# A change to a kernel

A Trainium2 kernel in raw Bass for eight cores. Each change is traced through the code before it is run; then its result is given, and at the end why.

## The inputs

From the reference program:

~~~python
kernel_name = 'mk_prb_d1_jaxref_1024_2b498a'
def setup_inputs(seed: int = 0):
    np.random.seed(seed)
    _w = jnp.asarray
    def _L0_attn_setup():
        import jax, jax.numpy as jnp
        import numpy as np
        B, S, D_IN, D_OUT = (4, 2048, 1024, 1024)
        key = jax.random.key(seed)
        ks = jax.random.split(key, 7)
        return {'X': jax.random.normal(ks[0], (B, S, D_IN), dtype=jnp.float32), 'Wq': jax.random.normal(ks[1], (D_IN, D_OUT), dtype=jnp.float32) * (1.0 / np.sqrt(D_IN)), 'bq': jax.random.normal(ks[2], (D_OUT,), dtype=jnp.float32) * 0.02, 'Wk': jax.random.normal(ks[3], (D_IN, D_OUT), dtype=jnp.float32) * (1.0 / np.sqrt(D_IN)), 'bk': jax.random.normal(ks[4], (D_OUT,), dtype=jnp.float32) * 0.02, 'Wv': jax.random.normal(ks[5], (D_IN, D_OUT), dtype=jnp.float32) * (1.0 / np.sqrt(D_IN)), 'bv': jax.random.normal(ks[6], (D_OUT,), dtype=jnp.float32) * 0.02}
    _L0_attn_in = _L0_attn_setup()
    def _L0_ffn_setup():
        import jax, jax.numpy as jnp
        import numpy as np
        EMB = 1024
        FF = 4 * EMB
        def _ternary(w):
            scale = jnp.maximum(jnp.mean(jnp.abs(w)), 1e-08)
            w_t = jnp.clip(jnp.round(w / scale), -1.0, 1.0)
            return w + jax.lax.stop_gradient(w_t - w)
        key = jax.random.key(seed)
        kx, k1, k2, kb1, kb2 = jax.random.split(key, 5)
        x = jax.random.normal(kx, (4, 2048, EMB), dtype=jnp.float32)
        lim1 = 1.0 / np.sqrt(EMB)
        lim2 = 1.0 / np.sqrt(FF)
        W1 = jax.random.uniform(k1, (FF, EMB), jnp.float32, -lim1, lim1)
        b1 = jax.random.uniform(kb1, (FF,), jnp.float32, -lim1, lim1)
        W2 = jax.random.uniform(k2, (EMB, FF), jnp.float32, -lim2, lim2)
        b2 = jax.random.uniform(kb2, (EMB,), jnp.float32, -lim2, lim2)
        return {'x': x, 'W1': W1, 'b1': b1, 'W2': W2, 'b2': b2}
    _L0_ffn_in = _L0_ffn_setup()
    _d = {
        "L0_attn_X": _L0_attn_in["X"],
        "L0_attn_Wq": _L0_attn_in["Wq"],
        "L0_attn_bq": _L0_attn_in["bq"],
        "L0_attn_Wk": _L0_attn_in["Wk"],
        "L0_attn_bk": _L0_attn_in["bk"],
        "L0_attn_Wv": _L0_attn_in["Wv"],
        "L0_attn_bv": _L0_attn_in["bv"],
        "L0_ffn_W1": _L0_ffn_in["W1"],
        "L0_ffn_b1": _L0_ffn_in["b1"],
        "L0_ffn_W2": _L0_ffn_in["W2"],
        "L0_ffn_b2": _L0_ffn_in["b2"],
    }
    _x0 = _d["L0_attn_X"]
    _d["L0_attn_X"] = jax.random.normal(jax.random.fold_in(jax.random.key(seed), 1), (16, 4096, 1024), dtype=_x0.dtype)
    del _x0
    return _d
~~~

## The kernel

This version passes the check below.

~~~python
import numpy as np
import ml_dtypes
from contextlib import ExitStack
import concourse.bass as bass
import concourse.mybir as mybir
from concourse.bass_utils import run_bass_kernel_spmd
F32 = mybir.dt.float32
BF16 = mybir.dt.bfloat16
F16 = mybir.dt.float16
FP8 = mybir.dt.float8e4
AF = mybir.ActivationFunctionType
ALU = mybir.AluOpType
AX = mybir.AxisListType
D = 1024
FF = 4096
NJ = 8
NFT = 32
INV = 1.0 / 32.0
G = 8
NZ = 10
RING = (6, 7, 0, 1, 2, 3)
class Steps:
    def __init__(self, eng, sem):
        self.eng = eng
        self.sem = sem
        self.n = 0
    def mark(self, ins):
        ins.then_inc(self.sem, 1)
        self.n += 1
    def settle(self):
        self.eng.wait_ge(self.sem, self.n)
def build_program(nc, B, SEQ):
    NG = B * G
    NT = 4 * NG
    ROWS = B * SEQ
    assert SEQ == G * 512 and B == 2
    x_h = nc.dram_tensor("x", [ROWS, D], F32, kind="ExternalInput")
    wqt_h = nc.dram_tensor("wqt", [D, D], F32, kind="ExternalInput")
    wkt_h = nc.dram_tensor("wkt", [D, D], F32, kind="ExternalInput")
    wv_h = nc.dram_tensor("wv", [D, D], F32, kind="ExternalInput")
    w1t_h = nc.dram_tensor("w1t", [D, FF], F32, kind="ExternalInput")
    w2t_h = nc.dram_tensor("w2t", [FF, D], F32, kind="ExternalInput")
    bq_h = nc.dram_tensor("bq_l", [128, 8], F32, kind="ExternalInput")
    bk_h = nc.dram_tensor("bk_l", [128, 8], F32, kind="ExternalInput")
    b1_h = nc.dram_tensor("b1_l", [128, 32], F32, kind="ExternalInput")
    bv_h = nc.dram_tensor("bv_r", [1, D], F32, kind="ExternalInput")
    b2_h = nc.dram_tensor("b2_r", [1, D], F32, kind="ExternalInput")
    id_h = nc.dram_tensor("ident", [128, 128], BF16, kind="ExternalInput")
    mask_h = nc.dram_tensor("maskneg", [128, 128], BF16, kind="ExternalInput")
    nmi_h = nc.dram_tensor("nm_init", [128, 32 * NZ], F32, kind="ExternalInput")
    zi_h = nc.dram_tensor("z_init", [128, 32 * NZ], F32, kind="ExternalInput")
    out_h = nc.dram_tensor("out", [ROWS, D], F32, kind="ExternalOutput")
    xs_h = nc.dram_tensor("xs", [NG * 128, 4096], BF16, kind="Internal")
    ctx = ExitStack()
    def sb(name, shape, dt):
        return ctx.enter_context(nc.sbuf_tensor(name, shape, dt))
    def sem(name):
        return ctx.enter_context(nc.semaphore(name))
    xnt = sb("xnt", [128, G * 4096], BF16)
    w1s = sb("w1s", [128, NJ * FF], FP8)
    w2s = sb("w2s", [128, NFT * D], FP8)
    r1 = sb("r1", [128, 16384], BF16)
    r2 = sb("r2", [128, 9216], F32)
    r3 = sb("r3", [128, 2304], F32)
    b1l = sb("b1l", [128, 32], F32)
    bql = sb("bql", [128, 8], F32)
    bkl = sb("bkl", [128, 8], F32)
    bqb = sb("bqb", [128, 8], BF16)
    csb = sb("csb", [128, 8], F32)
    kap = sb("kap", [128, 1], F32)
    ident = sb("ident_sb", [128, 128], BF16)
    bst = sb("bst", [128, 4 * 12], F32)
    mv = sb("mv", [128, 4 * 2], F32)
    vpe = sb("vpe", [128, 4], F32)
    lnv = sb("lnv", [128, 4], F32)
    rstd = sb("rstd", [128, 4], F32)
    dd = sb("dd", [128, NT], F32)
    rr = sb("rr", [128, NT], F32)
    mrow = sb("mrow", [128, 32], F32)
    zrow = sb("zrow", [128, 32], F32)
    rz = sb("rz", [128, 32], F32)
    thr = sb("thr", [128, 4], F32)
    acc = sb("acc", [128, 64], F32)
    csum = sb("csum", [128, 2], F32)
    ones = sb("ones_sb", [128, 128], F32)
    wq = w1s[:, 0:16384].bitcast(BF16)
    wk = w1s[:, 16384:32768].bitcast(BF16)
    bkb = w2s[:, 0:2048].bitcast(BF16)
    wqf = xnt[:, 16384:32768].bitcast(F32)
    wkf = [xnt[:, 8192:16384].bitcast(F32), w2s[:, 16384:32768].bitcast(F32)]
    absb = w2s[:].bitcast(F32)
    aw = r1[:, 0:8192]
    qt = r1[:, 8192:16384]
    ht = r1[:].bitcast(F16)
    w2x = xnt[:, 8192:20480].bitcast(FP8)
    hx = xnt[:, 20480:32768].bitcast(F16)
    xld = r2[:, 0:4096]
    xnb = r2[:, 4096:6144].bitcast(BF16)
    stg = r2[:, 6144:9216]
    xo = r2[:, 0:5120]
    wv = r2[:, 5120:9216].bitcast(BF16)
    wbk = r3[:, 0:1024]
    junk = r3[:, 1024:1536].bitcast(BF16)
    nm = r3[:, 1536:1536 + 32 * NZ]
    zc = r3[:, 1856:1856 + 32 * NZ]
    maskneg = r3[:, 2176:2240].bitcast(BF16)
    bvb = r3[:, 0:1024]
    b2b = r3[:, 1024:2048]
    ps = ctx.enter_context(nc.psum_tensor("ps", [128, 8 * 512], F32))
    def bank(b, w=512):
        return ps[:, b * 512:b * 512 + w]
    def bank16(b):
        return ps[:, b * 512:(b + 1) * 512].bitcast(BF16)
    d_c = sem("d_c")
    d_b = sem("d_b")
    d_wq = [sem(f"d_wq{i}") for i in range(8)]
    d_wk = [sem(f"d_wk{i}") for i in range(16)]
    d_x = [sem(f"d_x{i}") for i in range(8)]
    d_abs = [sem(f"d_abs{i}") for i in range(6)]
    d_stg = [sem(f"d_stg{i}") for i in range(3)]
    d_xs = sem("d_xs")
    d_ini = [sem("d_ini0"), sem("d_ini1")]
    d_wv = sem("d_wv")
    d_bb = sem("d_bb")
    d_xr = [sem(f"d_xr{i}") for i in range(2)]
    d_xo = [sem(f"d_xo{i}") for i in range(5)]
    d_out = [sem(f"d_out{i}") for i in range(5)]
    pe_t = sem("pe_t")
    pe_b = sem("pe_b")
    pe_a = sem("pe_a")
    pe_c = sem("pe_c")
    pe_q = sem("pe_q")
    pe_s = sem("pe_s")
    pe_r = sem("pe_r")
    pe_h = sem("pe_h")
    pe_v = sem("pe_v")
    pe_o = sem("pe_o")
    a_own = sem("a_own")
    a_wq = sem("a_wq")
    a_xt = sem("a_xt")
    a_rs = sem("a_rs")
    a_a = sem("a_a")
    a_c = sem("a_c")
    a_q = sem("a_q")
    a_e = sem("a_e")
    a_abs = sem("a_abs")
    a_f = sem("a_f")
    a_h = sem("a_h")
    v_own = sem("v_own")
    v_bk = sem("v_bk")
    v_var = sem("v_var")
    v_xn = sem("v_xn")
    v_wk = sem("v_wk")
    v_kap = sem("v_kap")
    v_wbk = sem("v_wbk")
    v_dot = sem("v_dot")
    v_a = sem("v_a")
    v_mx = sem("v_mx")
    v_cs = sem("v_cs")
    v_thr = sem("v_thr")
    v_w = sem("v_w")
    v_m = sem("v_m")
    v_fin = sem("v_fin")
    v_v = sem("v_v")
    v_o = sem("v_o")
    v_hx = sem("v_hx")
    v_w2 = sem("v_w2")
    p_add = sem("p_add")
    def tb(n):
        b, g = divmod(n, G)
        return b * 4 * 36 + 2 * g * (g + 1)
    def terms(n):
        return 4 * (n % G) + 4
    def q_after(n):
        if n == G - 1:
            return [G, G + 1]
        return [n + 2] if n != G - 2 and n + 2 < NG else []
    takers = [("q", n, e) for n in range(2) for e in range(8)]
    for n in range(NG):
        takers += [("s", n, k) for k in range(terms(n))]
        takers += [("q", m, e) for m in q_after(n) for e in range(8)]
    turn = {t: i for i, t in enumerate(takers)}
    def ring(kind, n, k):
        return RING[turn[kind, n, k] % 6]
    def some(places, count):
        return [places[i * len(places) // count] for i in range(count)]
    abs_at = {}
    for first, last, base in ((0, 5, 0), (5, 8, 32)):
        free = [t for t in takers if (t[0] == "s" and first <= t[1] < last and t[2] >= 4)
                or (t[0] == "q" and first + 2 <= t[1] < min(last + 1, G) and t[2] % 2 == 1)]
        for i, t in enumerate(some(free[:-3], 32)):
            abs_at.setdefault(t, []).append(base + i)
    tern_at = {}
    free = [t for t in takers if t[0] == "s" and t[2] % 2 == 1 and
            (t[1] in (5, 6) or t[1] == 7 and t[2] > 16 or 11 <= t[1] < 15 or t[1] == 15 and t[2] < 28)]
    for i, t in enumerate(some(free, 64)):
        tern_at.setdefault(t, []).append(i)
    stats_at, norm_at = {}, {}
    for m in range(2, NG):
        for i in range(4):
            if m == G + 1:
                stats_at["s", G - 1, 4 + 2 * i] = 4 * m + i
                norm_at["s", G - 1, 12 + i] = 4 * m + i
            else:
                stats_at["q", m - 1, i] = 4 * m + i
                norm_at["q", m - 1, (4, 5, 6, 7)[i]] = 4 * m + i
    trans_at, dot_at = {}, {}
    for m in range(2, NG):
        for i in range(4):
            if m == G:
                trans_at[G - 1, 4 + i] = 4 * m + i
                dot_at[G - 2, 2 * i] = 4 * m + i
            elif m == G + 1:
                trans_at[G - 1, 18 + i] = 4 * m + i
                dot_at[G - 1, 20 + 2 * i] = 4 * m + i
            else:
                trans_at[m - 2, i] = 4 * m + i
                dot_at[m - 2, i if m % G == 2 else 2 * i] = 4 * m + i
    A_REST = [(6, 0, 6), (7, 0, 7), (0, 1, 0), (1, 1, 1), (2, 1, 2), (3, 1, 3), (4, 1, 6), (5, 1, 7), (6, 1, 0), (7, 1, 1)]
    def w_src(k):
        if k < 32:
            j, q = divmod(k, 4)
            return w1t_h.ap()[j * 128:(j + 1) * 128, q * 1024:(q + 1) * 1024]
        return w2t_h.ap()[(k - 32) * 128:(k - 31) * 128, :]
    def w_dst(k):
        return w1s[:, k * 1024:(k + 1) * 1024] if k < 32 else w2s[:, (k - 32) * 1024:(k - 31) * 1024]
    def x_rows(q):
        return x_h.ap()[q * 128:(q + 1) * 128, :]
    def x_slot(q):
        return q % 8 if q < 24 else q % 4
    def x_use(q):
        return q // 8 + 1 if q < 24 else 3 + (q - 24) // 4 + (x_slot(q) < 4)
    def x_tile(q):
        s = x_slot(q)
        if s == 7:
            return absb[:, 1024:2048]
        o = s * 1024 if s < 4 else 6144 + (s - 4) * 1024
        return r2[:, o:o + 1024]
    order = list(range(G, NG)) + list(range(G))
    def row_tile(k):
        i, p, m = k // 4, k % 4 // 2, k % 2
        return 4 * order[i] + p + 2 * m
    def w2q(k, j):
        return w2s[:, k * 16384:(k + 1) * 16384].rearrange("p (f c) -> p f c", f=16)[:, :, j * 512:(j + 1) * 512]
    def w2sum(s):
        return w2x[:, s * 8192:(s + 1) * 8192].rearrange("p (f c) -> p f c", f=16)
    def hq(i, k):
        return ht[:, k * 8192:(k + 1) * 8192].rearrange("p (f c) -> p f c", f=16)[:, :, i * 256:(i + 1) * 256]
    def adds(m):
        return 12 * (m // 7) + (2, 4, 6, 7, 8, 10, 12)[m % 7]
    def hsum(s):
        return hx[:, s * 4096:(s + 1) * 4096].rearrange("p (f c) -> p f c", f=16)
    def sync_prog(sp):
        def load_x(n):
            for q in range(4 * n, 4 * n + 4):
                if q >= 8:
                    sp.wait_ge(v_xn, q - 8 + 1 if q < 28 else q - 4 + 1)
                sp.dma_start(x_tile(q), x_rows(q)).then_inc(d_x[x_slot(q)], 16)
        def keep(n):
            sp.wait_ge(a_xt, 4 * n + 4)
            sp.dma_start(xs_h.ap()[n * 128:(n + 1) * 128, :], xnt[:, (n % G) * 4096:(n % G + 1) * 4096]).then_inc(d_xs, 16)
        for o in range(8):
            sp.dma_start(wqf[:, o * 1024:(o + 1) * 1024], wqt_h.ap()[o * 128:(o + 1) * 128, :]).then_inc(d_wq[o], 16)
        load_x(0)
        sp.dma_start(nm, nmi_h.ap()).then_inc(d_ini[0], 16)
        sp.dma_start(zc, zi_h.ap()).then_inc(d_ini[1], 16)
        load_x(1)
        load_x(2)
        keep(0)
        keep(1)
        load_x(3)
        for n in range(NG):
            if n + 2 < G or G + 2 <= n + 2 < NG:
                keep(n + 2)
            if n == G - 1:
                sp.wait_ge(v_fin, 1)
                sp.dma_start(nm, nmi_h.ap()).then_inc(d_ini[0], 16)
                sp.dma_start(zc, zi_h.ap()).then_inc(d_ini[1], 16)
            if n + 4 < NG:
                load_x(n + 4)
        sp.wait_ge(v_xn, NT)
        sp.wait_ge(v_dot, NT)
        sp.wait_ge(pe_t, NT)
        def load_xo(k):
            sp.dma_start(xo[:, (k % 5) * 1024:(k % 5 + 1) * 1024], x_rows(row_tile(k))).then_inc(d_xo[k % 5], 16)
        for k in range(5):
            load_xo(k)
        sp.wait_ge(v_fin, 2)
        sp.dma_start(bvb, bv_h.ap().to_broadcast([128, D])).then_inc(d_bb, 16)
        sp.dma_start(b2b, b2_h.ap().to_broadcast([128, D])).then_inc(d_bb, 16)
        sp.wait_ge(d_xs, 16 * (NG - 2))
        for k in range(NT):
            q = row_tile(k)
            sp.wait_ge(v_o, 12 * (k // 2) + 11 + k % 2)
            sp.dma_start(out_h.ap()[q * 128:(q + 1) * 128, :], xo[:, (k % 5) * 1024:(k % 5 + 1) * 1024]
                         ).then_inc(d_out[k % 5], 16)
            if k % 4 == 3 and k // 4 + 2 < NG:
                i = k // 4 + 2
                sp.wait_ge(pe_v, k + 1)
                sp.dma_start(xnt[:, (i % 2) * 4096:(i % 2 + 1) * 4096], xs_h.ap()[order[i] * 128:(order[i] + 1) * 128, :]
                             ).then_inc(d_xr[i % 2], 16)
            if k + 5 < NT:
                sp.wait_ge(d_out[k % 5], 16 * (k // 5 + 1))
                load_xo(k + 5)
        for s in range(5):
            sp.wait_ge(d_out[s], 16 * ((NT - 1 - s) // 5 + 1))
    def pool_prog(gp):
        def load_abs(k):
            if k >= 6:
                gp.wait_ge(a_abs, k - 5)
            s = 2 + k % 6
            gp.dma_start(absb[:, s * 1024:(s + 1) * 1024], w_src(k)).then_inc(d_abs[k % 6], 16)
        def load_tern(k):
            if k >= 3:
                gp.wait_ge(v_w, k - 2)
            gp.dma_start(stg[:, (k % 3) * 1024:(k % 3 + 1) * 1024], w_src(k)).then_inc(d_stg[k % 3], 16)
        for dst, src in ((bql[:], bq_h.ap()), (bkl[:], bk_h.ap())):
            gp.dma_start(dst, src).then_inc(d_b, 16)
        for dst, src in ((ident[:], id_h.ap()), (b1l[:], b1_h.ap()), (maskneg, mask_h.ap())):
            gp.dma_start(dst, src).then_inc(d_c, 16)
        gp.wait_ge(v_wk, 16)
        for k in range(6):
            load_abs(k)
        for kind, n, k in takers:
            if (kind, n, k) == ("s", 5, 0):
                gp.wait_ge(v_xn, 24)
                for i in range(3):
                    load_tern(i)
            for i in abs_at.get((kind, n, k), []):
                if i + 6 < 64:
                    load_abs(i + 6)
            for i in tern_at.get((kind, n, k), []):
                if i + 3 < 64:
                    load_tern(i + 3)
        gp.wait_ge(v_w, 64)
        gp.wait_ge(pe_t, NT)
        gp.wait_ge(v_dot, NT)
        gp.dma_start(wv.rearrange("p (j c) -> p j c", j=NJ),
                     wv_h.ap().rearrange("(j p) c -> p j c", p=128)).then_inc(d_wv, 16)
        gp.wait_ge(d_bb, 32)
        gp.wait_ge(v_w2, 5)
        for k in range(NT):
            gp.wait_ge(d_xo[k % 5], 16 * (k // 5 + 1))
            xt = xo[:, (k % 5) * 1024:(k % 5 + 1) * 1024]
            gp.tensor_tensor(xt, xt, b2b, ALU.add).then_inc(p_add, 1)
    def vector_prog(v):
        own = Steps(v, v_own)
        def stats(q):
            i = q % 4
            v.wait_ge(d_x[x_slot(q)], 16 * x_use(q))
            for h in range(2):
                own.mark(v.bn_stats(bst[:, i * 12 + h * 6:i * 12 + h * 6 + 6], x_tile(q)[:, h * 512:(h + 1) * 512]))
            if i == 3:
                own.settle()
                for i in range(4):
                    own.mark(v.bn_aggr(mv[:, 2 * i:2 * i + 2], bst[:, i * 12:(i + 1) * 12]))
                own.settle()
                v.tensor_scalar(vpe[:], mv[:].rearrange("p (i k) -> p i k", k=2)[:, :, 1], 1e-5, None, ALU.add
                                ).then_inc(v_var, 1)
        def norm(q):
            i = q % 4
            v.wait_ge(a_rs, q // 4 + 1)
            if q >= 4:
                v.wait_ge(pe_t, q - 3)
                v.wait_ge(v_dot, q - 3)
            v.tensor_scalar(xnb[:, i * 1024:(i + 1) * 1024], x_tile(q), mv[:, 2 * i:2 * i + 1], rstd[:, i:i + 1],
                            ALU.subtract, ALU.mult).then_inc(v_xn, 1)
        def dot(q):
            v.wait_ge(v_xn, q + 1)
            v.wait_ge(v_dot, q)
            v.scalar_tensor_tensor(junk, xnb[:, q % 4 * 1024:(q % 4 + 1) * 1024], 1.0, wbk, ALU.bypass, ALU.mult,
                                   accum_out=dd[:, q:q + 1]).then_inc(v_dot, 1)
        def term(n, k):
            g = n % G
            c, qp = divmod(k, 4)
            w = 512 if c < g else (qp + 1) * 128
            col = (4 * g + qp) * NZ + (c if c < g else G)
            m = tb(n) + k
            v.wait_ge(pe_s, m + 1)
            v.reduce_max(nm[:, col:col + 1], bank(ring("s", n, k), w), axis=AX.X, negate=True).then_inc(v_mx, 1)
        def ternary(k):
            src = stg[:, (k % 3) * 1024:(k % 3 + 1) * 1024]
            w = k // 32
            v.wait_ge(d_stg[k % 3], 16 * (k // 3 + 1))
            own.mark(v.tensor_scalar(w_dst(k), src, thr[:, 2 * w + 1:2 * w + 2], None, ALU.is_lt,
                                 saturate=False))
            own.settle()
            v.scalar_tensor_tensor(w_dst(k), src, thr[:, 2 * w:2 * w + 1], w_dst(k), ALU.is_gt, ALU.subtract,
                                   saturate=False
                                   ).then_inc(v_w, 1)
        def weight_sum(w):
            v.wait_ge(a_abs, 32 * w + 32)
            v.reduce_sum(csum[:, w:w + 1], acc[:, 32 * w:32 * w + 32], axis=AX.X).then_inc(v_cs, 1)
        def thresholds(w):
            v.wait_ge(pe_r, w + 1)
            nw = float(FF * D)
            own.mark(v.tensor_scalar(thr[:, 2 * w:2 * w + 1], bank(4, 1), 0.5 / nw, 0.5e-8, ALU.mult, ALU.max))
            own.settle()
            v.tensor_scalar(thr[:, 2 * w + 1:2 * w + 2], thr[:, 2 * w:2 * w + 1], -1.0, None, ALU.mult).then_inc(v_thr, 1)
            v.wait_ge(v_thr, w + 1)
        def final(b):
            nm3 = nm.rearrange("p (t k) -> p t k", k=NZ)
            zc3 = zc.rearrange("p (t k) -> p t k", k=NZ)
            last = tb(b * G + G - 1) + 4 * G
            v.wait_ge(v_mx, last)
            v.wait_ge(a_e, last)
            v.wait_ge(v_dot, (b + 1) * 32)
            db = dd[:, b * 32:b * 32 + 32]
            own.mark(v.tensor_scalar(db, db, kap[:, 0:1], None, ALU.add))
            own.settle()
            own.mark(v.tensor_tensor(nm3[:, :, G + 1], nm3[:, :, G + 1], db, ALU.add))
            own.settle()
            own.mark(v.tensor_reduce(mrow[:], nm3, axis=AX.X, op=ALU.min))
            own.settle()
            v.tensor_tensor(nm3, nm3, mrow[:].unsqueeze(2).to_broadcast([128, 32, NZ]), ALU.subtract).then_inc(v_m, 1)
            v.wait_ge(a_f, b + 1)
            own.mark(v.tensor_tensor(zc, zc, nm, ALU.mult))
            own.settle()
            own.mark(v.tensor_reduce(zrow[:], zc3, axis=AX.X, op=ALU.add))
            own.settle()
            own.mark(v.reciprocal(rz[:], zrow[:]))
            own.settle()
            v.tensor_tensor(rr[:, b * 32:b * 32 + 32], zrow[:], rz[:], ALU.mult).then_inc(v_fin, 1)
        def second_half(o):
            v.wait_ge(d_wk[8 + o], 16)
            v.tensor_copy(wk[:, o * 1024 + 512:(o + 1) * 1024],
                          wkf[o // 4][:, (o % 4) * 1024 + 512:(o % 4) * 1024 + 1024]).then_inc(v_wk, 1)
        own.mark(v.memset(ones[:], 1.0))
        v.wait_ge(d_b, 32)
        own.mark(v.tensor_copy(bqb[:], bql[:]))
        v.tensor_copy(bkb.rearrange("p (o m) -> p o m", o=NJ), bkl[:].unsqueeze(2).to_broadcast([128, NJ, 128])
                      ).then_inc(v_bk, 1)
        for o in range(8):
            v.wait_ge(d_wk[o], 16)
            v.tensor_copy(wk[:, o * 1024:o * 1024 + 512], wkf[o // 4][:, (o % 4) * 1024:(o % 4) * 1024 + 512]
                          ).then_inc(v_wk, 1)
        for o in range(4):
            second_half(o)
        v.wait_ge(pe_b, 2)
        for h in range(2):
            v.tensor_scalar(wbk[:, h * 512:(h + 1) * 512], bank(6 + h), INV, None, ALU.mult).then_inc(v_wbk, 1)
        v.wait_ge(pe_a, 6)
        v.tensor_scalar(aw[:, 5 * 1024:5 * 1024 + 512], bank(5), INV, None, ALU.mult).then_inc(v_a, 1)
        for o in range(4, 8):
            second_half(o)
        for q in range(4):
            stats(q)
        for q in range(4):
            norm(q)
        v.wait_ge(v_wbk, 2)
        for q in range(4):
            dot(q)
        for q in range(4, 8):
            stats(q)
        v.wait_ge(pe_c, 2)
        v.tensor_scalar(kap[:], bank(3, 1), INV, None, ALU.mult).then_inc(v_kap, 1)
        for q in range(4, 8):
            norm(q)
        for q in range(4, 8):
            dot(q)
        v.wait_ge(d_ini[0], 16)
        v.wait_ge(v_kap, 1)
        for kind, n, k in takers:
            if kind == "s":
                if (n, k) == (G, 0):
                    v.wait_ge(d_ini[0], 32)
                term(n, k)
                if (n, k) in dot_at:
                    dot(dot_at[n, k])
            elif n in (6, G):
                if k == 0 and n == G:
                    final(0)
                if k == 1:
                    weight_sum(0 if n == 6 else 1)
                if k == 6:
                    thresholds(0 if n == 6 else 1)
            if (kind, n, k) in stats_at:
                stats(stats_at[kind, n, k])
            if (kind, n, k) in norm_at:
                norm(norm_at[kind, n, k])
            for i in tern_at.get((kind, n, k), []):
                ternary(i)
        final(1)
        v.wait_ge(pe_s, tb(NG))
        v.wait_ge(d_xs, 16 * (NG - 2))
        v.wait_ge(v_w, 64)
        for out, a, b, op in ((w2sum(1), w2q(1, 0), w2q(1, 1), ALU.add), (w2q(1, 0), w2q(1, 0), w2q(0, 0), ALU.subtract),
                              (w2sum(2), w2q(0, 0), w2q(1, 1), ALU.add), (w2sum(0), w2q(0, 0), w2q(0, 1), ALU.add),
                              (w2q(0, 1), w2q(0, 1), w2q(1, 1), ALU.subtract)):
            for f in range(0, 16, 2):
                fs = slice(f, f + 2)
                k = v.tensor_tensor(out[:, fs, :], a[:, fs, :], b[:, fs, :], op, saturate=False)
                if f < 14:
                    own.mark(k)
            k.then_inc(v_w2, 1)
        v.wait_ge(d_bb, 32)
        v.wait_ge(v_fin, 2)
        def rcol(k):
            return rr[:, row_tile(k):row_tile(k) + 1]
        def xtile(k):
            return xo[:, (k % 5) * 1024:(k % 5 + 1) * 1024]
        def bias(k):
            v.wait_ge(p_add, k + 1)
            own.mark(v.scalar_tensor_tensor(xtile(k), bvb, rcol(k), xtile(k), ALU.mult, ALU.add))
        def attention(k):
            v.wait_ge(pe_v, k + 1)
            own.settle()
            v.wait_ge(v_o, 12 * (k // 2) + 6 * (k % 2))
            v.scalar_tensor_tensor(xtile(k), ps[:, 6 * 512:8 * 512], rcol(k), xtile(k), ALU.mult, ALU.add).then_inc(v_v, 1)
            v.wait_ge(v_v, k + 1)
        def take(P, s, n, k, h, minus=False):
            m = 7 * P + s
            v.wait_ge(pe_o, m + 1)
            v.wait_ge(v_o, 12 * P + n)
            xh = xtile(k)[:, h * 512:(h + 1) * 512]
            v.tensor_tensor(xh, xh, bank(m % 4), ALU.subtract if minus else ALU.add).then_inc(v_o, 1)
        for i in range(NG):
            for u in range(0, 16, 2):
                if i == 0 and u in (8, 10):
                    bias(u // 2 - 4)
                us = slice(u, u + 2)
                v.wait_ge(a_h, i * NFT + 18 + u)
                a11, a12, a21, a22 = (hq(r, k)[:, us, :] for r in range(2) for k in range(2))
                own.mark(v.tensor_tensor(hsum(1)[:, us, :], a21, a22, ALU.add))
                own.mark(v.tensor_tensor(hsum(0)[:, us, :], a11, a22, ALU.add))
                own.mark(v.tensor_tensor(hsum(2)[:, us, :], a11, a12, ALU.add))
                own.mark(v.tensor_tensor(a21, a21, a11, ALU.subtract))
                v.tensor_tensor(a12, a12, a22, ALU.subtract).then_inc(v_hx, 1)
            for p in range(2):
                P = 2 * i + p
                k0, k1 = 2 * P, 2 * P + 1
                attention(k0)
                take(P, 0, 0, k1, 0)
                take(P, 0, 1, k0, 0)
                take(P, 1, 2, k1, 0)
                take(P, 1, 3, k1, 1, True)
                take(P, 2, 4, k1, 1)
                take(P, 2, 5, k0, 0)
                attention(k1)
                take(P, 3, 6, k1, 1)
                take(P, 4, 7, k0, 0)
                take(P, 5, 8, k0, 0, True)
                take(P, 5, 9, k0, 1)
                take(P, 6, 10, k0, 1)
                take(P, 6, 11, k1, 1)
                for k in (k0 + 2, k1 + 2):
                    if k < NT:
                        bias(k)
    def scalar_prog(a):
        own = Steps(a, a_own)
        def rstds(n):
            a.wait_ge(v_var, n + 1)
            if n >= 1:
                a.wait_ge(v_xn, 4 * n)
            own.mark(a.activation(lnv[:], vpe[:], AF.Ln))
            own.settle()
            a.activation(rstd[:], lnv[:], AF.Exp, scale=-0.5).then_inc(a_rs, 1)
        def term(n, k):
            g = n % G
            c, qp = divmod(k, 4)
            w = 512 if c < g else (qp + 1) * 128
            col = (4 * g + qp) * NZ + (c if c < g else G)
            src = bank(ring("s", n, k), w)
            a.wait_ge(v_mx, tb(n) + k + 1)
            a.activation(src, src, AF.Exp, bias=nm[:, col:col + 1], accum_out=zc[:, col:col + 1]).then_inc(a_e, 1)
        def absolute(k):
            s = 2 + k % 6
            src = absb[:, s * 1024:(s + 1) * 1024]
            a.wait_ge(d_abs[k % 6], 16 * (k // 6 + 1))
            a.activation(src, src, AF.Abs, accum_out=acc[:, k:k + 1]).then_inc(a_abs, 1)
        def query(n, e):
            a.wait_ge(pe_q, 8 * n + e + 1)
            a.activation(qt[:, (n % 2) * 4096 + e * 512:(n % 2) * 4096 + (e + 1) * 512], bank(ring("q", n, e)), AF.Identity,
                         bias=csb[:, e:e + 1]).then_inc(a_q, 1)
        def evac_t(q):
            n, i = divmod(q, 4)
            if n >= G:
                a.wait_ge(d_xs, 16 * (n - G + 1))
            elif n == 2:
                a.wait_ge(v_wk, 16)
            slot = xnt[:, (n % G) * 4096:(n % G + 1) * 4096].rearrange("p (j c) -> p j c", j=NJ)
            a.wait_ge(pe_t, q + 1)
            a.activation(slot[:, :, i * 128:(i + 1) * 128], bank16(4 + q % 2).rearrange("p (j c) -> p j c", j=NJ), AF.Copy
                         ).then_inc(a_xt, 1)
        for h in range(2):
            for o in range(8):
                a.dma_start(wkf[o // 4][:, (o % 4) * 1024 + h * 512:(o % 4) * 1024 + (h + 1) * 512],
                            wkt_h.ap()[o * 128:(o + 1) * 128, h * 512:(h + 1) * 512]).then_inc(d_wk[8 * h + o], 16)
        for o in range(8):
            a.wait_ge(d_wq[o], 16)
            a.activation(wq[:, o * 1024:(o + 1) * 1024], wqf[:, o * 1024:(o + 1) * 1024], AF.Copy).then_inc(a_wq, 1)
        for i in range(5):
            a.wait_ge(pe_a, i + 1)
            a.activation(aw[:, i * 1024:i * 1024 + 512], bank(i), AF.Copy, scale=INV).then_inc(a_a, 1)
        for i in range(10):
            if i == 6:
                rstds(0)
            dt, h, b = A_REST[i]
            a.wait_ge(pe_a, 6 + i + 1)
            a.activation(aw[:, dt * 1024 + h * 512:dt * 1024 + (h + 1) * 512], bank(b), AF.Copy, scale=INV
                         ).then_inc(a_a, 1)
        for q in range(4):
            evac_t(q)
        a.wait_ge(pe_c, 1)
        a.activation(csb[:], bank(2, 8), AF.Copy, scale=INV).then_inc(a_c, 1)
        a.wait_ge(a_c, 1)
        a.wait_ge(d_ini[1], 16)
        for kind, n, k in takers:
            if kind == "s":
                if (n, k) == (G, 0):
                    a.wait_ge(d_ini[1], 32)
                term(n, k)
                if (n, k) in trans_at:
                    evac_t(trans_at[n, k])
                if (n, k) == (G - 1, 10):
                    rstds(G + 1)
                if n % G == G - 1 and k == terms(n) - 1:
                    b = n // G
                    a.wait_ge(v_m, b + 1)
                    a.activation(nm, nm, AF.Exp, scale=-1.0).then_inc(a_f, 1)
            else:
                query(n, k)
                if n == 0:
                    if k == 0:
                        rstds(1)
                    if k >= 4:
                        evac_t(k)
                if k == 3 and n >= 1 and ("q", n, 0) in stats_at:
                    rstds(n + 1)
            for i in abs_at.get((kind, n, k), []):
                absolute(i)
        for i in range(NG):
            for f in range(NFT):
                m = i * NFT + f
                a.wait_ge(pe_h, m + 1)
                a.activation(ht[:, f * 512:(f + 1) * 512], bank(4 + f % 2), AF.Gelu, bias=b1l[:, f:f + 1]).then_inc(a_h, 1)
    def tensor_prog(t):
        def transpose(q):
            t.wait_ge(v_xn, q + 1)
            if q >= 2:
                t.wait_ge(a_xt, q - 1)
            for j in range(NJ):
                k = t.transpose(bank16(4 + q % 2)[:, j * 128:(j + 1) * 128],
                                xnb[:, q % 4 * 1024 + j * 128:q % 4 * 1024 + (j + 1) * 128], ident[:])
            k.then_inc(pe_t, 1)
        def bank_free(kind, n, k):
            i = turn[kind, n, k] - 6
            if i >= 0:
                kind, n, k = takers[i]
                if kind == "s":
                    t.wait_ge(a_e, tb(n) + k + 1)
                else:
                    t.wait_ge(a_q, 8 * n + k + 1)
        def query(n, e):
            slot = (n % G) * 4096
            b = bank(ring("q", n, e))
            t.wait_ge(a_xt, 4 * n + 4)
            bank_free("q", n, e)
            for j in range(NJ):
                k = t.matmul(b, aw[:, j * 1024 + e * 128:j * 1024 + (e + 1) * 128],
                             xnt[:, slot + j * 512:slot + (j + 1) * 512], start=j == 0, stop=j == NJ - 1)
            k.then_inc(pe_q, 1)
        def score(n, k):
            g = n % G
            c, qp = divmod(k, 4)
            w = 512 if c < g else (qp + 1) * 128
            b = bank(ring("s", n, k), w)
            t.wait_ge(a_q, 8 * n + 8)
            bank_free("s", n, k)
            for j in range(NJ):
                o = (n % 2) * 4096 + j * 512 + qp * 128
                m = t.matmul(b, qt[:, o:o + 128], xnt[:, c * 4096 + j * 512:c * 4096 + j * 512 + w],
                             start=j == 0, stop=j == NJ - 1)
                if j == 0 and c == g:
                    t.matmul(b[:, w - 128:w], ident[:], maskneg, start=False, stop=False)
            m.then_inc(pe_s, 1)
        t.wait_ge(v_bk, 1)
        for o in range(NJ):
            t.wait_ge(a_wq, o + 1)
            t.wait_ge(v_wk, o + 1)
            for h in range(2):
                k = t.matmul(bank(6 + h), bkb[:, o * 128:(o + 1) * 128], wq[:, o * 1024 + h * 512:o * 1024 + (h + 1) * 512],
                             start=o == 0, stop=o == NJ - 1)
                if o == NJ - 1:
                    k.then_inc(pe_b, 1)
            for dt in range(6):
                k = t.matmul(bank(dt), wq[:, o * 1024 + dt * 128:o * 1024 + (dt + 1) * 128], wk[:, o * 1024:o * 1024 + 512],
                             start=o == 0, stop=o == NJ - 1)
                if o == NJ - 1:
                    k.then_inc(pe_a, 1)
        for i in range(10):
            dt, h, b = A_REST[i]
            if i < 2:
                t.wait_ge(v_wbk, i + 1)
            elif i < 6:
                t.wait_ge(a_a, i - 1)
            else:
                t.wait_ge(a_a, 5 + i - 6 + 1)
            for o in range(NJ):
                if h == 1:
                    t.wait_ge(v_wk, 8 + o + 1)
                k = t.matmul(bank(b), wq[:, o * 1024 + dt * 128:o * 1024 + (dt + 1) * 128],
                             wk[:, o * 1024 + h * 512:o * 1024 + (h + 1) * 512], start=o == 0, stop=o == NJ - 1)
            k.then_inc(pe_a, 1)
        t.wait_ge(d_c, 16 * 3)
        t.wait_ge(v_a, 1)
        t.wait_ge(a_a, 5)
        for q in range(4):
            transpose(q)
        t.wait_ge(a_a, 5 + 5 + 1)
        for e in range(8):
            for o in range(NJ):
                k = t.matmul(bank(2)[:, e:e + 1], wk[:, o * 1024 + e * 128:o * 1024 + (e + 1) * 128], bqb[:, o:o + 1],
                             start=o == 0, stop=o == NJ - 1)
        k.then_inc(pe_c, 1)
        for o in range(NJ):
            k = t.matmul(bank(3, 1), bkb[:, o * 128:(o + 1) * 128], bqb[:, o:o + 1], start=o == 0, stop=o == NJ - 1)
        k.then_inc(pe_c, 1)
        t.wait_ge(a_a, 15)
        for kind, n, k in takers:
            if kind == "s":
                score(n, k)
                if (n, k) in trans_at:
                    transpose(trans_at[n, k])
            else:
                if n == 0 and k == 4:
                    t.wait_ge(a_c, 1)
                    t.wait_ge(v_kap, 1)
                query(n, k)
                if n == 0 and k >= 4:
                    transpose(k)
                if n in (6, G) and k == 4:
                    w = 0 if n == 6 else 1
                    t.wait_ge(v_cs, w + 1)
                    t.matmul(bank(4, 1), ones[:], csum[:, w:w + 1], start=True, stop=True).then_inc(pe_r, 1)
                if n in (6, G) and k == 7:
                    t.wait_ge(v_thr, 1 if n == 6 else 2)
        def values(i, k):
            r = k % 4 // 2 + 2 * (k % 2)
            slot = (i % 2) * 4096
            if k == 0:
                t.wait_ge(d_wv, 16)
            else:
                t.wait_ge(v_v, k)
            for h in range(2):
                for j in range(NJ):
                    m = t.matmul(bank(6 + h), xnt[:, slot + j * 512 + r * 128:slot + j * 512 + (r + 1) * 128],
                                 wv[:, j * 1024 + h * 512:j * 1024 + (h + 1) * 512], start=j == 0, stop=j == NJ - 1)
            m.then_inc(pe_v, 1)
        def product(P, s, a, b):
            m = 7 * P + s
            if m >= 4:
                t.wait_ge(v_o, adds(m - 4))
            r = P % 2 * 128
            for f in range(16):
                k = t.matmul(bank(m % 4), a[:, f, r:r + 128], b[:, f, :], start=f == 0, stop=f == 15)
            k.then_inc(pe_o, 1)
        t.wait_ge(v_w, 32)
        for i in range(NG):
            slot = (i % 2) * 4096
            if i == 0:
                t.wait_ge(a_e, tb(NG))
            if i >= 2:
                t.wait_ge(d_xr[i % 2], 16 * (i // 2))
            for f in range(NFT):
                m = i * NFT + f
                if m >= 2:
                    t.wait_ge(a_h, m - 1)
                for j in range(NJ):
                    k = t.matmul(bank(4 + f % 2), w1s[:, j * FF + f * 128:j * FF + (f + 1) * 128],
                                 xnt[:, slot + j * 512:slot + (j + 1) * 512], start=j == 0, stop=j == NJ - 1)
                k.then_inc(pe_h, 1)
            for p in range(2):
                P = 2 * i + p
                values(i, 2 * P)
                if p == 0:
                    t.wait_ge(a_h, (i + 1) * NFT)
                if P == 0:
                    t.wait_ge(v_w2, 5)
                    t.wait_ge(a_e, tb(NG))
                product(P, 0, hq(1, 1), w2q(1, 0))
                t.wait_ge(v_hx, 8 * i + 8)
                product(P, 1, hsum(1), w2q(0, 0))
                product(P, 2, hsum(0), w2sum(2))
                values(i, 2 * P + 1)
                product(P, 3, hq(1, 0), w2sum(0))
                product(P, 4, hq(0, 1), w2sum(1))
                product(P, 5, hsum(2), w2q(1, 1))
                product(P, 6, hq(0, 0), w2q(0, 1))
    blk = ctx.enter_context(nc.Block())
    blk.sync(sync_prog)
    blk.gpsimd(pool_prog)
    blk.vector(vector_prog)
    blk.scalar(scalar_prog)
    blk.tensor(tensor_prog)
    ctx.close()
    return nc
def _host_inputs(L0_attn_Wq, L0_attn_bq, L0_attn_Wk, L0_attn_bk, L0_attn_Wv, L0_attn_bv,
                 L0_ffn_W1, L0_ffn_b1, L0_ffn_W2, L0_ffn_b2):
    f32 = lambda a: np.ascontiguousarray(np.asarray(a, dtype=np.float32))
    maskneg = np.triu(np.full((128, 128), -1e30, dtype=np.float32), 1).astype(ml_dtypes.bfloat16)
    nm_init = np.full((128, 32, NZ), 1e30, dtype=np.float32)
    z_init = np.zeros((128, 32, NZ), dtype=np.float32)
    for t in range(32):
        z_init[:, t, NZ - 1] = 4095 - 128 * t - np.arange(128)
    nm_init[:, :, NZ - 1] = 0.0
    nm_init[127, 31, NZ - 1] = 1e30
    common = {
        "wqt": f32(np.asarray(L0_attn_Wq).T), "wkt": f32(np.asarray(L0_attn_Wk).T), "wv": f32(L0_attn_Wv),
        "w1t": f32(np.asarray(L0_ffn_W1).T), "w2t": f32(np.asarray(L0_ffn_W2).T),
        "bq_l": f32(np.asarray(L0_attn_bq).reshape(8, 128).T),
        "bk_l": f32(np.asarray(L0_attn_bk).reshape(8, 128).T),
        "b1_l": f32(np.asarray(L0_ffn_b1).reshape(32, 128).T),
        "bv_r": f32(np.asarray(L0_attn_bv).reshape(1, D)),
        "b2_r": f32(np.asarray(L0_ffn_b2).reshape(1, D)),
        "ident": np.eye(128, dtype=ml_dtypes.bfloat16),
        "maskneg": maskneg,
        "nm_init": nm_init.reshape(128, 32 * NZ),
        "z_init": z_init.reshape(128, 32 * NZ),
    }
    return common
def kernel(L0_attn_X, L0_attn_Wq, L0_attn_bq, L0_attn_Wk, L0_attn_bk,
           L0_attn_Wv, L0_attn_bv, L0_ffn_W1, L0_ffn_b1, L0_ffn_W2, L0_ffn_b2):
    NB, SEQ, _ = L0_attn_X.shape
    ncores = 8
    bpc = NB // ncores
    X = np.ascontiguousarray(np.asarray(L0_attn_X, dtype=np.float32)).reshape(NB * SEQ, D)
    common = _host_inputs(L0_attn_Wq, L0_attn_bq, L0_attn_Wk, L0_attn_bk, L0_attn_Wv,
                          L0_attn_bv, L0_ffn_W1, L0_ffn_b1, L0_ffn_W2, L0_ffn_b2)
    nc = bass.Bass("TRN2", target_bir_lowering=False)
    build_program(nc, bpc, SEQ)
    in_maps = []
    for c in range(ncores):
        m = dict(common)
        m["x"] = np.ascontiguousarray(X[c * bpc * SEQ:(c + 1) * bpc * SEQ, :])
        in_maps.append(m)
    res = run_bass_kernel_spmd(nc, in_maps, core_ids=list(range(ncores)))
    out = np.concatenate([np.asarray(r["out"]) for r in res.results], axis=0)
    return out.reshape(NB, SEQ, D)
~~~

## The check

Each version is built for the chip and then run in the instruction-level simulator with its race detector on. The run must end, and the outputs must be finite and agree with the reference within bounds. A version can fail by a data race, a semaphore race, a deadlock, NaN or inf, wrong values, a read of memory that it has not written, or a refusal by the build. The simulator fills memory that was never written with NaN and refuses most reads of bytes that still belong to an earlier tile.

## Change 1, to the kernel above

~~~diff
--- before.py
+++ after.py
@@ -163,6 +163,7 @@
     v_fin = sem("v_fin")
     v_v = sem("v_v")
     v_o = sem("v_o")
+    v_b0 = sem("v_b0")
     v_hx = sem("v_hx")
     v_w2 = sem("v_w2")
     p_add = sem("p_add")
@@ -261,10 +262,13 @@
             sp.dma_start(xs_h.ap()[n * 128:(n + 1) * 128, :], xnt[:, (n % G) * 4096:(n % G + 1) * 4096]).then_inc(d_xs, 16)
         for o in range(8):
             sp.dma_start(wqf[:, o * 1024:(o + 1) * 1024], wqt_h.ap()[o * 128:(o + 1) * 128, :]).then_inc(d_wq[o], 16)
+        for o in range(8):
+            sp.dma_start(wkf[o // 4][:, (o % 4) * 1024 + 512:(o % 4) * 1024 + 1024],
+                         wkt_h.ap()[o * 128:(o + 1) * 128, 512:1024]).then_inc(d_wk[8 + o], 16)
         load_x(0)
+        load_x(1)
         sp.dma_start(nm, nmi_h.ap()).then_inc(d_ini[0], 16)
         sp.dma_start(zc, zi_h.ap()).then_inc(d_ini[1], 16)
-        load_x(1)
         load_x(2)
         keep(0)
         keep(1)
@@ -292,6 +296,8 @@
         for k in range(NT):
             q = row_tile(k)
             sp.wait_ge(v_o, 12 * (k // 2) + 11 + k % 2)
+            if k == 0:
+                sp.wait_ge(v_b0, 1)
             sp.dma_start(out_h.ap()[q * 128:(q + 1) * 128, :], xo[:, (k % 5) * 1024:(k % 5 + 1) * 1024]
                          ).then_inc(d_out[k % 5], 16)
             if k % 4 == 3 and k // 4 + 2 < NG:
@@ -319,6 +325,7 @@
         for dst, src in ((ident[:], id_h.ap()), (b1l[:], b1_h.ap()), (maskneg, mask_h.ap())):
             gp.dma_start(dst, src).then_inc(d_c, 16)
         gp.wait_ge(v_wk, 16)
+        gp.wait_ge(d_x[3], 16)
         for k in range(6):
             load_abs(k)
         for kind, n, k in takers:
@@ -338,7 +345,7 @@
         gp.dma_start(wv.rearrange("p (j c) -> p j c", j=NJ),
                      wv_h.ap().rearrange("(j p) c -> p j c", p=128)).then_inc(d_wv, 16)
         gp.wait_ge(d_bb, 32)
-        gp.wait_ge(v_w2, 5)
+        gp.wait_ge(v_hx, 8)
         for k in range(NT):
             gp.wait_ge(d_xo[k % 5], 16 * (k // 5 + 1))
             xt = xo[:, (k % 5) * 1024:(k % 5 + 1) * 1024]
@@ -516,8 +523,6 @@
             v.tensor_tensor(xh, xh, bank(m % 4), ALU.subtract if minus else ALU.add).then_inc(v_o, 1)
         for i in range(NG):
             for u in range(0, 16, 2):
-                if i == 0 and u in (8, 10):
-                    bias(u // 2 - 4)
                 us = slice(u, u + 2)
                 v.wait_ge(a_h, i * NFT + 18 + u)
                 a11, a12, a21, a22 = (hq(r, k)[:, us, :] for r in range(2) for k in range(2))
@@ -543,9 +548,12 @@
                 take(P, 5, 9, k0, 1)
                 take(P, 6, 10, k0, 1)
                 take(P, 6, 11, k1, 1)
-                for k in (k0 + 2, k1 + 2):
-                    if k < NT:
+                for k in (k0, k1, k0 + 2, k1 + 2):
+                    if k < NT and (P == 0 or k > k1):
                         bias(k)
+                if P == 0:
+                    own.settle()
+                    v.tensor_copy(mrow[:, 0:1], zrow[:, 0:1]).then_inc(v_b0, 1)
     def scalar_prog(a):
         own = Steps(a, a_own)
         def rstds(n):
@@ -582,10 +590,9 @@
             a.wait_ge(pe_t, q + 1)
             a.activation(slot[:, :, i * 128:(i + 1) * 128], bank16(4 + q % 2).rearrange("p (j c) -> p j c", j=NJ), AF.Copy
                          ).then_inc(a_xt, 1)
-        for h in range(2):
-            for o in range(8):
-                a.dma_start(wkf[o // 4][:, (o % 4) * 1024 + h * 512:(o % 4) * 1024 + (h + 1) * 512],
-                            wkt_h.ap()[o * 128:(o + 1) * 128, h * 512:(h + 1) * 512]).then_inc(d_wk[8 * h + o], 16)
+        for o in range(8):
+            a.dma_start(wkf[o // 4][:, (o % 4) * 1024:(o % 4) * 1024 + 512], wkt_h.ap()[o * 128:(o + 1) * 128, 0:512]
+                        ).then_inc(d_wk[o], 16)
         for o in range(8):
             a.wait_ge(d_wq[o], 16)
             a.activation(wq[:, o * 1024:(o + 1) * 1024], wqf[:, o * 1024:(o + 1) * 1024], AF.Copy).then_inc(a_wq, 1)
~~~

### Trace

1. Hunks in order.
 - New semaphore `v_b0`.
 - `sync_prog`: eight DMAs of the second halves of `wkt` go onto the sync queue, into `wkf` on `d_wk[8+o]`. `load_x(1)` moves ahead of the `nm`/`zc` loads.
 - `sync_prog` tail: at k == 0, `sp.wait_ge(v_b0, 1)` comes before the first output DMA.
 - `pool_prog`: an extra `gp.wait_ge(d_x[3], 16)` before the first `load_abs`.
 - `pool_prog`: `gp.wait_ge(v_w2, 5)` becomes `gp.wait_ge(v_hx, 8)` before the adds into `xo`.
 - `vector_prog`: `bias(0)` and `bias(1)` leave the `hsum` loop (u = 8, 10).
 - `vector_prog`: they reappear after `take(P, 6, 11, ...)` of P = 0, with a settle and a small copy that raises `v_b0`.
 - `scalar_prog`: only the first halves of `wkt` remain there.

2. `wkt` halves. The old code filled `d_wk[8 * h + o]` for h = 0, 1. Now scalar fills `d_wk[o]` and sync fills `d_wk[8 + o]`, one DMA each, 16 increments each. Columns: scalar writes `(o % 4) * 1024` for 512, sync writes the next 512, so they are disjoint. Readers: `second_half(o)` waits `d_wk[8 + o]` for 16. Could the destination be in use by something else? `wkf[0]` is `xnt` columns 8192 to 16383 and `wqf` is columns 16384 to 32767. `wkf[1]` is bytes 16384 to 32767 of `w2s`, while `bkb` is bytes 0 to 2047. Nothing meets them. Later overwrites come from `evac_t` at n = 2, behind `a.wait_ge(v_wk, 16)`, and from `load_abs`, behind `gp.wait_ge(v_wk, 16)`. Closed.

3. `load_x(1)` earlier. q = 4..7 carry no wait. Slots 4, 5, 6 are `r2` columns 6144 to 9215, and slot 7 is `absb[:, 1024:2048]`, bytes 4096 to 8191 of `w2s`. Neither touches `bkb`, `wkf[1]` or `r3`. Closed.

4. `gp.wait_ge(d_x[3], 16)`. Increments of `d_x[3]`: q = 3, then q = 11, and so on. Can 16 be reached by a mixture? q = 11 is issued only after `sp.wait_ge(v_xn, 4)`. `v_xn` reaches 4 after `norm(3)`, which follows `stats(3)` and its `v.wait_ge(d_x[x_slot(q)], 16 * x_use(q))`, so q = 3 has fully landed before q = 11 starts. The first 16 belong to q = 3 alone. Can it hang? q = 3 is loaded without a wait. Closed.

5. `gp.wait_ge(v_hx, 8)`, cycle check. `v_hx` rises once per u in `range(0, 16, 2)`, so eight times in i = 0. Those trips wait `a_h` at 18, 20, ..., 32, which need `pe_h` 32. TensorE issues all 32 of these products before `values(0, 0)`, so they do not need `pe_v` or `v_v`. The removed `bias` calls were the only waits on `p_add` inside that loop. With them gone no cycle forms: the vector engine reaches `v_hx` = 8, then gpsimd starts its adds. The matching counts hold for the rest: `p_add` reaches 64 in order. No deadlock here.

6. What the moved `bias` carried. `bias(k)` holds `v.wait_ge(p_add, k + 1)`. Previously, at i = 0, this made the vector engine wait `p_add` >= 1 and >= 2 before `attention(0)`. In turn `p_add` = 1 implied `gp.wait_ge(d_xo[0], 16)`, so the load of row tile 0 was covered too. Which wait now stands between the gpsimd add on tile 0 and the first vector access to it?
 Vector order for P = 0 is now: eighth `v_hx` increment, then `attention(0)`. Its waits are `pe_v` >= 1, `own.settle()` on `v_own`, and `v_o` >= 0. Then
 `v.scalar_tensor_tensor(xtile(k), ps[:, 6 * 512:8 * 512], rcol(k), xtile(k), ALU.mult, ALU.add)`
 reads and writes `xo` columns 0 to 1023.
 Gpsimd order: `v_hx` >= 8, then `d_xo[0]` >= 16, then `gp.tensor_tensor(xt, xt, b2b, ALU.add)` on `xo` columns 0 to 1023, then `p_add` = 1.

7. Does an indirect path order them? `pe_v` = 1 comes from `values(0, 0)`, which waits `d_wv` >= 16. That DMA is issued by gpsimd before its adds, so it does not cover them. The matmuls of i = 0 depend on `a_h`, `v_w`, `a_e` and `xnt`, none of which follows `p_add`. `v_own` counts vector instructions: the `v_w2` sums, `hsum` sums and earlier ones, none of which waits `p_add` for tile 0. `v_o` >= 0 is empty. Going the other way, after its `wv` load `gp` waits `d_bb` 32, `v_hx` 8 and `d_xo[0]`, and `v_hx` = 8 is raised before `attention(0)` is issued. So the gpsimd read-modify-write and the vector read-modify-write of the same 1024 columns are unordered both ways. Both are released by nearly the same event. Under the Trainium skill's big-picture page, engines run in parallel and are ordered only by semaphores. Either write can therefore lose the other's contribution.

8. The same for the load. `load_xo(0)` writes `xo` columns 0 to 1023 on the sync queue with `d_xo[0]`. The vector engine never waits `d_xo`. It waits `d_bb` 32, whose DMAs are issued later on the same queue, but the DMA page says that completion is not FIFO per issuing engine. So that DMA against `attention(0)` is also without a printed order.

9. Tile 1. `take(0, 0, 0, k1, 0)` writes `xtile(1)` columns 0 to 511 after `pe_o` >= 1 and `v_o` >= 0, again without `p_add` >= 2. The gpsimd add for k = 1 is unordered with it and with `attention(1)`. Tiles 2 and 3 are fine: `bias(2)` and `bias(3)` wait `p_add` 3 and 4 before P = 1 touches them.

10. `bias(1)` after `take(P, 6, 11, k1, 1)`. Take 11 writes `xtile(1)` columns 512 to 1023 and raises `v_o` to 12. `bias(0)` and `bias(1)` wait only `p_add`. `bias(1)` then reads `xtile(1)` with no wait on `v_o` 12. The VectorE page says that the DRAIN does not make a same-engine read after write safe without a semaphore, though it adds that one intervening DVE op removes the stale read seen there. `bias(0)` is such an op, but no semaphore orders the pair for a detector. `bias(0)` itself is covered: take 11 waits `v_o` >= 11, which includes take 10.

11. `v_b0`. `own.settle()` waits for all four biases, then the copy from `zrow` (written in `final`) into `mrow` raises `v_b0` once. Sync waits 1 before output k = 0, so outputs 0 and 1 see the biases. `mrow` and `zrow` have no other user by then. This guards the output DMA only, not `attention(0)`.

12. Weighing. The weight loads, the reordering and the pool wait on `d_x[3]` close, and no cycle appears. The first fault met is on `xo` tile 0: the gpsimd add, and the load before it, against `attention(0)`. No semaphore path exists on any schedule. Tile 1 and the take 11 to `bias(1)` pair follow. Wrong values could also result, but a detector that works from ordering reports the unordered accesses first. The forecast is a data race.

Verdict before the run: it fails with a data race (chance of passing: 3 in 100).

### Result

The version failed with a data race.

~~~text
RaceCondition: Single-core race (core 0)
READ(r2) without proper synchronization with prior op WRITE(r2) which is DVE instruction #878, but this READ is only synchronized with DVE instructions through #877.
Prior Instruction I-2669 : DVE TensorScalarPtr out=[dt.float32@r2_set:[[9216, 128], [1, 1024]]] in=[dt.float32@ps_set+3072:[[4096, 128], [1, 1024]], dt.float32@rr_set+32:[[64, 128], [1, 1]], dt.float32@r2_set:[[9216, 128], [1, 1024]]] op0=AluOpType.mult reverse0=False op1=AluOpType.add reverse1=False apply_transpose=False is_tensor_scalar_addr=False is_scalar_tensor_tensor=True is_tensor_tensor_scan=False negate_second_output=False  update:S[v_v]++1
Current Instruction I-771 :  PL TensorTensor out=[dt.float32@r2_set:[[9216, 128], [1, 1024]]] in=[dt.float32@r2_set:[[9216, 128], [1, 1024]], dt.float32@r3_set+1024:[[2304, 128], [1, 1024]]] op=AluOpType.add  update:S[p_add]++1
~~~

## Trying a fix

Steps 6 and 7 found it: DVE #878 (I-2669, rr column 32) is `attention(0)`, and Pool's I-771 is the first `b2b` add, ordered only through #877. The vector engine must wait `p_add` 2 before `attention(0)`; step 10's `bias(1)` needs `v_o` 12.

~~~diff
--- before.py
+++ after.py
@@ -535,4 +535,6 @@
                 P = 2 * i + p
                 k0, k1 = 2 * P, 2 * P + 1
+                if P == 0:
+                    v.wait_ge(p_add, 2)
                 attention(k0)
                 take(P, 0, 0, k1, 0)
@@ -549,4 +551,6 @@
                 take(P, 6, 10, k0, 1)
                 take(P, 6, 11, k1, 1)
+                if P == 0:
+                    v.wait_ge(v_o, 12)
                 for k in (k0, k1, k0 + 2, k1 + 2):
                     if k < NT and (P == 0 or k > k1):
~~~

Count 2 of `p_add` orders both Pool adds, and through `d_xo` both loads, before the vector engine touches tiles 0 and 1. Pool needs only `v_hx` 8, `d_bb` 32 and its loads, all reachable earlier, so no cycle forms. `v_o` is exactly 12 after take 11, so the second wait ends and covers both late biases. A hidden fault around the new `v_b0` copy or the output handoff is the remaining risk, and it looks small. Chance of passing: 93 in 100.

The patched version passed the check.

The run confirms that the two waits together give an order that the check accepts; it was not run on a chip, and neither wait was tested alone. The patch cures the fault and gives up the overlap of Pool's first two adds with `attention(0)`. "must wait `p_add` 2 before `attention(0)`" asks too much: 1 suffices there, 2 before `take(P, 0, 0, k1, 0)`. "Pool needs only" omits the earlier `v_w`, `pe_t` and `v_dot` waits.

## Why change 1 failed

The deciding rule comes from the Trainium skill's big-picture page: engines run in parallel and are ordered only by semaphores. Before the change, the `p_add` waits inside `bias(0)` and `bias(1)`, called at `u in (8, 10)`, stood ahead of `attention(0)` and protected tiles 0 and 1.

A chip could be harmed too: two unordered read-modify-writes of the same columns can lose one contribution.

The trace in hindsight. The forecast was right. Steps 6 and 7 decided it by finding no wait between the gpsimd add on tile 0 and `attention(0)`.

One step is too strong: step 8, with the words in step 12 that repeat it ("and the load before it"). It stops too early. The DMA page also makes each engine's increment land after that engine's earlier writes. The tile loads and the `d_bb` loads all span 128 partitions on the same queue, which by that page's rule most likely puts each on all 16 engines, so `d_bb` at 32 most likely covers the loads of tiles 0 and 1. The patched version's run does not test this: there `p_add` at 2 covers both loads anyway.

Step 9's tile 1 pair and step 10's pair, take 11 against `bias(1)`, were not named by the message. The patched version orders both, and no run shows either as a fault by itself.

To carry over. When a change moves a helper that carries a cross-engine wait, list the accesses that came after that wait and check that each still has an order with the other engine's access to the same buffer.
